# A change to a kernel

A Trainium2 kernel in raw Bass. Each change is traced through the code before it is run; then its result is given, and at the end why.

## The inputs

From the reference program:

~~~python
kernel_name = 'mk_hybrid_d1_jaxref_r8_972ff3'
~~~

The reference program's inputs, by name, type and shape:

~~~text
L0_attn_a_query: float32 [4, 512, 128]
L0_attn_a_W_qkv: float32 [384, 128]
L0_attn_a_b_qkv: float32 [384]
L0_attn_a_W_out: float32 [128, 128]
L0_attn_a_b_out: float32 [128]
L0_attn_a_weight_q: float32 [16, 3, 8]
L0_attn_a_weight_v: float32 [16, 3, 8]
L0_attn_b_Wq: float32 [128, 128]
L0_attn_b_bq: float32 [128]
L0_attn_b_Wk: float32 [128, 128]
L0_attn_b_bk: float32 [128]
L0_attn_b_Wv: float32 [128, 128]
L0_attn_b_bv: float32 [128]
L0_attn_b_Wo: float32 [128, 128]
L0_attn_b_bo: float32 [128]
L0_attn_b_Ws: float32 [16, 128]
L0_attn_b_bs: float32 [16]
L0_ffn_Wg: float32 [128, 8]
L0_ffn_W1: float32 [8, 128, 256]
L0_ffn_W2: float32 [8, 256, 128]
~~~

## The kernel

This version passes the check below. Parts that the changes do not touch are left out, as marked.

~~~python
from contextlib import ExitStack
import concourse.bass as bass
from concourse import mybir
F32 = mybir.dt.float32
F16 = mybir.dt.float16
BF16 = mybir.dt.bfloat16
ALU = mybir.AluOpType
ACT = mybir.ActivationFunctionType
AX_X = mybir.AxisListType.X
P = 128
B, L, D = 4, 512, 128
T = L // P
H, DH = 16, 8
GROUPS, HG = 4, 4
E, HID = 8, 256
HALVES = HID // P
# ... lines 17 to 23 stand in the diff
KG0, KS0 = L, L + N_GLOBAL
PAIR_KEYS, TOP_KEYS = slice(L, L + 2 * N_GLOBAL), slice(L + 2 * N_GLOBAL, L + 2 * N_GLOBAL + K_TOP)
SPREADS = HG + HG // 2
TAKEN = -3.0e38
OFF = -1.0e30
SHIFT = 24
LOCAL, GLOBAL, TOP = range(3)
BANDS = [(0, 16, 0), (16, 32, 1), (32, 64, 2), (64, 128, None)]
GPAIR = 2
UNITS_Q = HG * (T + 1) + HG // GPAIR
GLOBAL_W, TOP_W = HG * T, HG * T + HG // GPAIR
UNITS = HG * T + HG + HG // 2
ROWS = T + 2
# ... lines 37 to 39 left out
SCORE_RING = 3
PART = DH + 1
NG = B * GROUPS
# ... lines 43 to 45 left out
    def link(self, ins):
        self.n += 1
        ins.then_inc(self.sem, 1)
        self.eng.wait_ge(self.sem, self.n)
# ... lines 50 to 74 left out
def row_of(unit):
    g, u = divmod(unit, UNITS)
    return g * ROWS + min(u // HG, T + 1)
NORM_AT, KV_AT, AGAIN_AT = 9, 13, 20
# ... lines 79 to 85 stand in the diff
IN_RING, Y_RING = 8, 4
# ... lines 87 to 91 left out
        self.tag, self.first, self.count = tag, first, count
# ... lines 93 to 101 left out
LATE = Wave("late", 0, 3)
PAIRS = EARLY.first * E
NT_EARLY, NT = EARLY.nt, LATE.nt
# ... lines 105 to 108 left out
TABLE_PAIR = {11: (0, 1), 12: (2,)}
# ... lines 110 to 117 stand in the diff
NORMS_C = {(0, 4): 2, (0, 7): 3}
# ... lines 119 to 131 left out
ROUTES = {(8, 7): 0, (12, 7): 1, (14, 6): 2}
# ... lines 133 to 139 stand in the diff
    for a in range(2, B):
        step = n + 1 - A_PERIOD * (a - 2)
        if (a, step) != (2, 0) and 0 <= step < 7:
            yield step, a
def shared_bank_uses():
    order = [("qk", 0), ("qk", 1), ("kv", 0), ("again", 0)]
    for g in range(NG):
        at = {NORM_AT: ("norm", g - 1)} if g else {KV_ONE: ("kv", 1)}
        if g + 2 < NG:
            at[qk_at(g)], at[KV_AT] = ("qk", g + 2), ("kv", g + 2)
# ... lines 150 to 156 stand in the diff
            if (g, u) in ROUTES:
                at[u] = ("route", ROUTES[g, u])
# ... lines 159 to 171 left out
    middle, last = first + (TILES_BESIDE[m] + 1) // 2, first + TILES_BESIDE[m]
# ... lines 173 to 177 left out
def build(nc, x, w_qv, w_out, haar, haar_inv, chan, rows, w_gate, w1, w2, w_qkv, w_s, w_o,
          ident, band_q, band_k, tri, iota, tie, kshift, out):
    ctx = ExitStack()
    with ctx:
        def sb(name, shape, dt=F32):
            return ctx.enter_context(nc.sbuf_tensor(name, shape, dt))
# ... lines 184 to 186 left out
        WOUT = sb("WOUT", [P, D])
# ... lines 188 to 200 stand in the diff
        BANDK = sb("BANDK", [P, 2, P], BF16)
        POS = sb("POS", [P, T, P])
        BANDK32, TRI32 = (POS[:, 2 * n:2 * n + 2, :].rearrange("p t s -> p (t s)") for n in range(2))
        SUM2 = sb("SUM2", [P, T * HG, DH])
        IOTA32 = SUM2[:, :, :].rearrange("p n d -> p (n d)")
        IDB = sb("IDB", [P, P], BF16)
        IDH = sb("IDH", [P, P], F16)
        TRI = sb("TRI", [P, 2, P], BF16)
        IOTA = sb("IOTA", [P, P], BF16)
        TIE = sb("TIE", [P, E, E])
        KSH = sb("KSH", [P, 3])
        WPROD = sb("WPROD", [P, 3])
        BQV = sb("BQV", [P, 2])
        HALF = sb("HALF", [P, T])
        ZERO = sb("ZERO", [P, 1])
        MEAN_C = sb("MEAN_C", [P, 2, T])
        X = sb("X", [P, B * T, D])
        XNT_ALL = sb("XNT_ALL", [P, B * L])
        COMB = sb("COMB", [P, B * T, E])
        QKV = sb("QKV", [P, B * T, 3 * D])
# ... lines 221 to 227 left out
        HXT = sb("HXT", [P, L])
        QS = sb("QS", [P, L])
        VS = sb("VS", [P, L])
        PR = sb("PR", [P, L])
# ... lines 232 to 235 left out
        GP = sb("GP", [P, T, E])
# ... lines 237 to 253 stand in the diff
        KZ_LATER = [[sb(f"KZ{n}{i}", [P, L]) for i in range(HG)] for n in "BC"]
        KZ = [[r[:, :].bitcast(F16) for r in (QS, VS, PR, HXT)],
              *([r[:, :].bitcast(F16) for r in later] for later in KZ_LATER)]
        VSEL = [sb(f"VSEL{n}", [P, HG, SLOT]) for n in range(3)]
# ... lines 258 to 277 left out
        GW, GK, GS = (small[:, n * T * E:(n + 1) * T * E].rearrange("p (t e) -> p t e", t=T) for n in range(3))
# ... lines 279 to 295 stand in the diff
        XROW["early"] = early[:, 0:2 * EARLY.jt * ROW_W].rearrange("p (k j c) -> p k j c", k=2, j=EARLY.jt)
# ... lines 297 to 300 left out
        early = early[:, (2 + Y_RING) * P:]
# ... lines 302 to 307 stand in the diff
        UP_BANK, DOWN_BANK = BANK[0:2], BANK[2:4]
# ... lines 309 to 312 left out
        MISC = BANK[7]
# ... lines 314 to 328 stand in the diff
        S = {n: sem(n) for n in names}
        F = [{n: sem(f"ffn{f}_{n}") for n in ("up", "relu", "square", "square_act", "down", "acc")}
             for f in range(2)]
        R = {w.tag: {n: sem(f"{w.tag}_{n}") for n in
# ... lines 333 to 337 left out
        Y_OUT = {w.tag: [R[w.tag][f"y_out{n}"] for n in range(Y_RING)] for w in (EARLY, LATE)}
# ... lines 339 to 348 stand in the diff
        def free(*use):
            return USES[use]
        def seq(b):
            return slice(b * T, (b + 1) * T)
        def cols(b, t=None):
            return slice(b * L, (b + 1) * L) if t is None else slice(b * L + t * P, b * L + (t + 1) * P)
# ... lines 355 to 369 left out
        def norm_tile(n, b, t):
# ... lines 371 to 375 left out
                return XN[("c", "c", "g", "t")[b]][:, t, :]
# ... lines 377 to 384 stand in the diff
        @block.sync
        def _(sp):
            sp.dma_start(X[:, seq(0), :], x[:, seq(0), :]).then_inc(S["x0_in"], 16)
            sp.dma_start(X[:, seq(1), :], x[:, seq(1), :]).then_inc(S["x1_in"], 16)
# ... lines 389 to 391 left out
            for dst, src in ((ROW[:, :], rows), (WOUT[:, :], w_out),
                             (HINV[:, :], haar_inv), (IDENT[:, :], ident), (WG[:, :], w_gate),
                             (TIE[:, :, :], tie)):
                sp.dma_start(dst, src).then_inc(S["first_in"], 16)
            for b in range(2, B):
# ... lines 397 to 404 stand in the diff
# ... lines 405 to 416 left out
            def spread_top(g):
# ... lines 418 to 423 stand in the diff
# ... lines 424 to 445 left out
            sp.wait_ge(S["a_x1"], B)
            for n in range(NT_EARLY):
                if n % READ == 0:
                    read = tile_numbers(EARLY, n)
# ... lines 450 to 455 stand in the diff
            results(EARLY)
# ... lines 457 to 462 stand in the diff
                sp.wait_ge(S["misc_free"], free("kv", g) + 1)
                spread_top(g)
            sp.wait_ge(R["late"]["table"], 1)
            sp.wait_ge(R["late"]["scattered"], 16 * 2 * LATE.jt)
# ... lines 467 to 486 left out
        def _(pool):
            steps = Steps(pool, S["pool_step"])
# ... lines 489 to 504 left out
            def stacks(b):
                qst, kst = QST[b % 2], KST[b % 2]
                q, k = heads(QKV[:, seq(b), 0:D]), heads(QKV[:, seq(b), D:2 * D])
                if b >= 2:
                    pool.wait_ge(S["misc_full"], full("again", (b - 1) * GROUPS - 1))
                    nc.gpsimd.memset(qst[:, :, :, SHIFT:SHIFT + 3], 0.0)
# ... lines 511 to 530 stand in the diff
                pool.wait_ge(S["att_done"], g)
                link(nc.gpsimd.tensor_tensor(VG[64:128, b, :], VG[64:128, b, :], ROW[64:128, 3 * D:4 * D], ALU.add))
                nc.gpsimd.tensor_tensor(x, x, ROW[:, D:4 * D].unsqueeze(1).to_broadcast([P, T, 3 * D]), ALU.add).then_inc(S["c_bias"], 1)
            def global_values(b):
# ... lines 535 to 537 left out
                pair = vgz[:, :, :].rearrange("p (m two) c -> p m two c", two=2)
# ... lines 539 to 553 stand in the diff
                c = g % GROUPS * HG * DH
                o = AT[:, :, c:c + HG * DH].rearrange("p t (i d) -> p t i d", i=HG)
                two = SUM2[:, :, :].rearrange("p (t i) d -> p t i d", t=T)
                third = NRM[:, :, 2, :].rearrange("p (t i) d -> p t i d", t=T)
                nc.gpsimd.tensor_tensor(o, two, third, ALU.add).then_inc(S["att_done"], 1)
# ... lines 559 to 586 left out
# ... lines 587 to 593 stand in the diff
            nc.gpsimd.tensor_copy(IDB[:, :], IDENT[:, :])
            nc.gpsimd.tensor_copy(IDH[:, :], IDENT[:, :]).then_inc(S["consts_ready"], 1)
# ... lines 596 to 618 left out
# ... lines 619 to 634 stand in the diff
                        with_bias(a, 4).then_inc(S["t_xb"], 1)
                b = g // GROUPS
                for a in range(WAVE):
                    if (g, a) in ((6, 0), (10, 1), (13, 2)):
# ... lines 639 to 659 stand in the diff
            attended(NG - 1)
# ... lines 661 to 665 left out
        def _(act):
# ... lines 667 to 694 left out
            def c_turned(c):
# ... lines 696 to 698 left out
                else:
                    act.wait_ge(S["c_t"], c + 1)
                    nc.scalar.copy(XNT_ALL[:, cols(c)], turn_bank(c)[:, :]).then_inc(S["c_t_s"], 1)
            def scores_out(w):
                if w:
                    act.wait_ge(S["misc_full"], full("score"))
# ... lines 705 to 712 stand in the diff
                    nc.scalar.activation(ATT[:, :], MISC[:, :], ACT.Copy, scale=1.0 / 3.0).then_inc(S["misc_free"], 1)
                elif k == 2:
                    act.wait_ge(S["misc_full"], full("tail", b, 2))
# ... lines 716 to 801 left out
            def value_first_parts(b):
                if b >= 2:
                    act.wait_ge(S["pv_done"], (b - 1) * GROUPS * ROWS)
                elif b == 0:
# ... lines 806 to 812 stand in the diff
                last = zero(st[:].rearrange("p t h c -> p (t h c)").bitcast(F32))
            last.then_inc(S["act_zero1"], 1)
# ... lines 815 to 884 left out
            for g in range(NG):
                b = g // GROUPS + 1
                for u in range(UNITS):
# ... lines 888 to 899 left out
# ... lines 900 to 906 stand in the diff
                    kind, *which = C_AT.get((g, u - 1), ("none",))
# ... lines 908 to 938 left out
        def _(dve):
# ... lines 940 to 1016 left out
            def table(w, part):
# ... lines 1018 to 1035 left out
                else:
                    link(nc.vector.tensor_tensor(ts, tile, ts, ALU.subtract))
# ... lines 1038 to 1049 stand in the diff
            def row_numbers(w):
# ... lines 1051 to 1106 left out
            def tail(b, k):
# ... lines 1108 to 1116 left out
                elif k == 3:
                    dve.wait_ge(S["misc_full"], full("tail", b, 3))
                    gate_differences(MISC[:, 0:T * E].rearrange("p (t e) -> p t e", t=T), S["misc_free"])
# ... lines 1120 to 1154 stand in the diff
                qst, h = QST[g // GROUPS % 2], g % GROUPS * HG + i
                dve.wait_ge(S["p1_done"], v + 1)
                if t < T:
                    lo, hi = key_range(t)
# ... lines 1159 to 1182 left out
            def maxima(units):
                for v in units:
                    g, w = divmod(v, UNITS_Q)
                    maximum(g, w)
# ... lines 1187 to 1256 left out
            for i in range(NT_EARLY):
# ... lines 1258 to 1294 stand in the diff
                        row_numbers(LATE)
                    if (g, u) in SLOTS_AT:
# ... lines 1297 to 1299 left out
                        dve.wait_ge(S["misc_free"], free("route", a) + 1)
                        places_of_rows(LATE, a)
                    if (g, u) in TABLE_STEPS:
# ... lines 1303 to 1312 stand in the diff
                        tail(NORMS[g, u], 2)
# ... lines 1314 to 1320 stand in the diff
# ... lines 1321 to 1353 left out
        def _(pe):
# ... lines 1355 to 1495 left out
            def keep_busy(bank, n):
                zeros = W12[:, E, :].bitcast(F16)
                for _ in range(n):
                    mm(bank[:, :], zeros[:, 0:P], zeros[:, 0:L], start=True, stop=True)
            def transpose_again(g):
# ... lines 1501 to 1523 stand in the diff
                if v >= SCORE_RING:
                    pe.wait_ge(S["max_done"], v - SCORE_RING + 1)
                bank = P1_BANK[v % SCORE_RING]
                q, k = QT1[g % 2], KZ[g % 3][i]
                if t < T:
                    if w == 0:
                        pe.wait_ge(S["misc_free"], free("qk", g) + 1)
                        pe.wait_ge(KEYS_IN[g % 2], spread_done(g))
                    lo, hi = key_range(t)
                    last = mm(bank[:, 0:(hi - lo) * P], q[:, t * P:(t + 1) * P], k[:, lo * P:hi * P], start=True, stop=True)
                elif t == T:
                    if i == 0:
                        pe.wait_ge(TOP_KEYS_IN[g % 2], top_spread_done(g))
                    for s in range(T):
                        last = mm(bank[:, s * K_TOP:(s + 1) * K_TOP], q[:, s * P:(s + 1) * P], k[:, TOP_KEYS], start=True, stop=True)
                else:
                    for s in range(T):
                        last = mm(bank[:, s * GPAIR * N_GLOBAL:(s + 1) * GPAIR * N_GLOBAL], q[:, s * P:(s + 1) * P], k[:, PAIR_KEYS],
                                  start=True, stop=True)
                last.then_inc(S["p1_done"], 1)
# ... lines 1544 to 1564 left out
            def pv(g, r):
# ... lines 1566 to 1571 stand in the diff
                for n in range(HG):
                    h = g % GROUPS * HG + n
                    out_n = OUT_BANK[32 * n:32 * n + 32, :]
                    if r < T:
                        pt = PT[(u + n) % PT_RING]
                        lo, hi = key_range(r)
# ... lines 1578 to 1586 left out
            def norm(g):
# ... lines 1588 to 1591 left out
                last.then_inc(S["misc_full"], 1)
            def sel_scores(w):
# ... lines 1594 to 1611 stand in the diff
# ... lines 1612 to 1624 left out
            keep_busy(UP_BANK[1], 2)
# ... lines 1626 to 1632 stand in the diff
                b, e = divmod(n, E)
# ... lines 1634 to 1685 left out
            pe.wait_ge(R["early"]["tile_y"], NT_EARLY)
            pe.wait_ge(S["c_stored"], 2 * (T + 1))
# ... lines 1688 to 1706 stand in the diff
# ... lines 1707 to 1710 left out
            for g in range(NG):
                for u in range(UNITS):
# ... lines 1713 to 1722 left out
# ... lines 1723 to 1729 stand in the diff
                    elif kind == "score":
                        sel_scores(1)
# ... lines 1732 to 1740 stand in the diff
                        a = ROUTES[g, u]
# ... lines 1742 to 1752 stand in the diff
# ... lines 1753 to 1777 left out
                    pe.wait_ge(R["late"]["tile_y"], NT)
# ... lines 1779 to 1800 left out
    chan = np.zeros((P, 10), f32)
# ... lines 1802 to 1807 left out
    w_s = np.zeros((D, SLOT), f32)
# ... lines 1809 to 1817 left out
    band_q = np.concatenate([np.where(j < i, OFF, 0), 0 * i, np.where(j > i, OFF, 0)], 1).astype(f32)
# ... lines 1819 to 1822 left out
    kshift = np.zeros((P, 3), f32)
# ... lines 1824 to 1845 left out
~~~

## The check

Each version is built for the chip and then run in the instruction-level simulator with its race detector on. The run must end, and the outputs must be finite and agree with the reference within bounds. A version can fail by a data race, a semaphore race, a deadlock, NaN or inf, wrong values, a read of memory that it has not written, or a refusal by the build. The simulator fills memory that was never written with NaN and refuses most reads of bytes that still belong to an earlier tile.

## Change 1, to the kernel above

~~~diff
--- before.py
+++ after.py
@@ -17,7 +17,12 @@
 N_GLOBAL = 64
 K_TOP = L // 4
 ROUNDS = K_TOP // 8
+PICKS = 3 * ROUNDS - 1
+REST = 16 * (11 + P // H)
+LH = L // 2
 SLOT = 32
+K_W = SLOT // 2
+KV_W = K_W + DH
 LN_EPS = 1e-5
 SCALE = float(1.0 / (DH ** 0.5))
 KW = L + N_GLOBAL + K_TOP
@@ -79,7 +84,7 @@
 KV_ONE = 2
 PAIR = 2
 ROWS_SEL = PAIR * SLOT
-MORE_ROUNDS = {(g, u) for g in range(1, 5) for u in (1, 4, 7, 11, 12, 17, 20)} | {(5, u) for u in (1, 2, 3, 5)}
+MORE_ROUNDS = {(g, u) for g in range(1, 5) for u in range(0, UNITS, 2)} | {(5, u) for u in (0, 2, 4)}
 A_PERIOD = 3
 LANE_BEFORE = {2: 0, 3: 2}
 GATE_SPREAD = ((0, 1, 2, 3, 4, 5),)
@@ -110,8 +115,8 @@
 C_PAIR = 8
 ZERO_PAIR = {2: (1, 0), 3: (1, 1), 4: (1, 2), 5: (1, 3), 6: (0, 0), 7: (0, 1), 8: (0, 2), 9: (0, 3)}
 C_TILE, SCORES_TILE, QKV_TILE, QK_TILE, VALUE_TILE = 2, 3, 7, {5: 0, 6: 1}, 4
-ROUNDS_TILE = {i: 1 + (i + 1) % 2 if i < 13 else 2 for i in range(4, NT_EARLY - 1)}
-VALUES_TILE = {7: (0, 1), 11: (2,), 15: (3,)}
+ROUNDS_TILE = {i: 2 if i < 12 else 3 for i in range(4, NT_EARLY - 1)}
+ROWS_TILE, STORE_TILE = 7, 12
 C_AT = {(0, 11): ("turn", 2), (0, 16): ("turn", 3), (0, 18): ("score",),
         (1, 6): ("qkv", 2, 0), (1, 17): ("qkv", 2, 1), (2, 6): ("qkv", 2, 2), (2, 17): ("qkv", 2, 3),
         (3, 6): ("qkv", 3, 0), (3, 17): ("qkv", 3, 1), (4, 6): ("qkv", 3, 2), (6, 7): ("qkv", 3, 3)}
@@ -133,7 +138,7 @@
 SLOTS_AT = {(8, 8): 0, (12, 8): 1, (14, 7): 2}
 TABLE_STEPS = {(14, 11): 0, (14, 14): 1, (14, 17): 2}
 SCATTERS = {9: (0, range(0, 4)), 10: (0, range(4, 8)), 13: (1, range(0, 8)), 14: (2, range(0, 8))}
-SEL_GROUP, SEL_AT, POS_AT = 5, 7, 11
+SEL_GROUP, SEL_AT = 5, 7
 def a_steps(n):
     if n < 2:
         yield 5 + n, 1
@@ -150,7 +155,7 @@
         if g + 1 < NG:
             at[AGAIN_AT] = ("again", g + 1)
         if g == SEL_GROUP:
-            at[SEL_AT], at[POS_AT] = ("sel",), ("pos",)
+            at[SEL_AT] = ("sel",)
         for u in range(UNITS):
             if (g, u) in TAILS:
                 at[u] = ("tail", *TAILS[g, u])
@@ -188,13 +193,15 @@
         HAAR = sb("HAAR", [P, P])
         HINV = sb("HINV", [P, P])
         CHAN = sb("CHAN", [P, 10])
+        BS = sb("BS", [P, 2])
+        PLACE = sb("PLACE", [P, B * H])
         ROW = sb("ROW", [P, 5 * D])
         WG = sb("WG", [P, E])
         W12 = sb("W12", [P, E + 1, HID + HALVES * D])
         W1 = W12[:, 0:E, 0:HID]
         W2 = W12[:, 0:E, HID:].rearrange("p e (h d) -> p e h d", h=HALVES)
         WQKV = sb("WQKV", [P, 3 * D])
-        WS = sb("WS", [P, SLOT])
+        WS = sb("WS", [P, SLOT + H])
         WO = sb("WO", [P, D])
         IDENT = sb("IDENT", [P, P])
         BANDQ = sb("BANDQ", [P, 3 * P])
@@ -237,17 +244,23 @@
         GT = sb("GT", [P, T, E, E])
         GQ = sb("GQ", [P, T, E, E])
         GR = sb("GR", [P, T, E])
-        SC = sb("SC", [P, L])
-        SW = sb("SW", [P, L])
-        M8 = sb("M8", [P, 8])
-        SEL = sb("SEL", [P, T, P], BF16)
+        SC = sb("SC", [P, LH])
+        SW = sb("SW", [P, LH])
+        BEST = sb("BEST", [P, 2, K_TOP])
+        FOUND = sb("FOUND", [P, K_TOP], mybir.dt.uint32)
+        TSEB = sb("TSEB", [P, 2, K_TOP])
+        HALF_B = sb("HALF_B", [P, 2, PAIR, H])
+        FIRST_HALF = sb("FIRST_HALF", [P, PAIR, H])
+        TOKEN = sb("TOKEN", [P, PAIR, H])
+        CHOSEN = sb("CHOSEN", [P, B * H], mybir.dt.uint32)
         QST = [sb(f"QST{n}", [P, T, H, SLOT], F16) for n in range(2)]
         KST = [sb(f"KST{n}", [P, T, H, SLOT], F16) for n in range(2)]
         V32 = [sb(f"V32{n}", [P, T, H, SLOT]) for n in range(2)]
-        VR = sb("VR", [P, T, H, DH])
-        V3 = [sb(f"V3{n}", [P, T, H, 3, DH], BF16) for n in range(2)]
+        KV = sb("KV", [P, T, H, KV_W])
+        GOT = [sb(f"GOT{n}", [P, HG, KV_W]) for n in range(2)]
+        GOT_K = [sb(f"GOT_K{n}", [P, HG, K_W]) for n in range(2)]
         VGZ = [sb(f"VGZ{n}", [P, H, SLOT]) for n in range(2)]
-        OH = [sb(f"OH{n}", [P, HG, T, P], BF16) for n in range(2)]
+        ROOM = [sb(f"ROOM{n}", [P, 2 * L]) for n in range(2)]
         QT1 = [sb(f"QT1{n}", [P, L], F16) for n in range(2)]
         QT2 = [sb(f"QT2{n}", [P, L], F16) for n in range(2)]
         KALL = [sb(f"KALL{n}", [P, KW], F16) for n in range(2)]
@@ -279,17 +292,16 @@
         NTE, FIRST, LAST, COUNT = (small[:, P + n * E:P + (n + 1) * E] for n in range(4))
         TE, TS = (small[:, 2 * P + n * NT:2 * P + (n + 1) * NT] for n in range(2))
         QKV_A, QKV_B = (QKV[:, lo:hi, :].rearrange("p n c -> p (n c)") for lo, hi in ((0, LATE.jt), (LATE.jt, B * T)))
-        OH_FREE = [oh[:].rearrange("p h t q -> p (h t q)").bitcast(F32) for oh in OH]
         XROW = {"late": QKV_A[:, 0:2 * LATE.jt * ROW_W].rearrange("p (k j c) -> p k j c", k=2, j=LATE.jt)}
         QKV_A = QKV_A[:, 2 * LATE.jt * ROW_W:]
         YST = {"late": [QKV_A[:, n * D:(n + 1) * D] for n in range(Y_RING)]}
         XTS = {"late": [QKV_B[:, IN_RING * ROW_W + n * P:IN_RING * ROW_W + (n + 1) * P] for n in range(2)]}
         TR = {"late": [QKV_A[:, Y_RING * P + n * HID:Y_RING * P + (n + 1) * HID] for n in range(2)]}
         XT_IN = {"late": [QKV_B[:, n * ROW_W:(n + 1) * ROW_W] for n in range(IN_RING)]}
-        TH = {"late": [OH_FREE[0][:, n * HID:(n + 1) * HID] for n in range(2)]}
+        TH = {"late": [ROOM[0][:, n * HID:(n + 1) * HID] for n in range(2)]}
         WST = {"late": [*KZ_LATER[0], *KZ_LATER[1]]}
         YB = {"late": [[r.rearrange("p (t d) -> p t d", t=T) for r in pair]
-                       for pair in ((QS[:, :], VS[:, :]), (PR[:, :], HXT[:, :]), (OH_FREE[1][:, 0:L], OH_FREE[1][:, L:2 * L]))]}
+                       for pair in ((QS[:, :], VS[:, :]), (PR[:, :], HXT[:, :]), (ROOM[1][:, 0:L], ROOM[1][:, L:2 * L]))]}
         early = QKV[:, EARLY.first * T:B * T, :].rearrange("p n c -> p (n c)")
         YB["early"] = [[early[:, n * L:(n + 1) * L].rearrange("p (t d) -> p t d", t=T) for n in (2 * b, 2 * b + 1)]
                        for b in range(EARLY.count)]
@@ -302,6 +314,7 @@
         TR["early"], TH["early"] = ([early[:, n * HID:(n + 1) * HID] for n in (k, k + 1)] for k in (0, 2))
         WST["early"] = [OS, AT[:, :, :].rearrange("p t d -> p (t d)"),
                         *(xb[:, :, :].rearrange("p t d -> p (t d)") for xb in XB), *RELU]
+        KV_ROWS = nc.dram_tensor("kv_rows", [B * L * H, KV_W], F32)
         XS = {w.tag: nc.dram_tensor("xs_" + w.tag, [w.slots, ROW_W], F32) for w in (EARLY, LATE)}
         YT = {w.tag: nc.dram_tensor("yt_" + w.tag, [2 * w.jt * P, D], F32) for w in (EARLY, LATE)}
         BANK = [ctx.enter_context(nc.psum_tensor(f"BANK{n}", [P, 512], F32)) for n in range(8)]
@@ -314,15 +327,15 @@
         T_BANK = {"early": BANK[0], "late": BANK[4]}
         U_BANK = {"early": BANK[1:3], "late": BANK[5:7]}
         D_BANK = {"early": BANK[3:5], "late": BANK[3:4]}
-        PLACE_BANK, IDLE_BANK = BANK[1], BANK[2]
+        IDLE_BANK = BANK[2]
         CHAIN_BANK = [BANK[4:7], (BANK[2], BANK[3], BANK[7])]
         MISC16 = MISC[:, :].bitcast(F16)
         names = """x0_in haar_in first_in x1_in x_in rest_in bias_ready consts_ready
             a_mv a_rstd a_xn a_haar a_haar_s a_qv a_q_s a_prod a_coef a_coef_s a_back a_xb a_x1
             g_mv g_rstd g_xn g_t g_t_s g_logit g_sub g_exp g_comb
             c_mv c_rstd c_xn c_t c_t_s c_qkv c_stored c_bias
-            sel_score sel_score_s sel_mask sel_t sel_t_s sel_pos sel_done
-            zero_ready act_zero0 act_zero1 act_zero2 heads_zero keys_in0 keys_in1 top_keys_in0 top_keys_in1 stack stack_hi value_hi stack_v onehot onehot_dve p1_done max_done
+            sel_score sel_score_s sel_found sel_t sel_done
+            zero_ready act_zero0 act_zero1 act_zero2 heads_zero keys_in0 keys_in1 top_keys_in0 top_keys_in1 stack stack_hi value_hi stack_v kv_ready kv_stored got0 got1 got_k p1_done max_done
             misc_full misc_free p2_done exp_done pv_done out_s att_done
             route x_sum
             t_xb t_mv t_rstd t_xn t_exp t_comb stored dve_step pool_step""".split()
@@ -339,10 +352,13 @@
         Y_IN = {w.tag: [R[w.tag][f"y_in{b}"] for b in range(w.count)] for w in (EARLY, LATE)}
         KEYS_IN = [S["keys_in0"], S["keys_in1"]]
         TOP_KEYS_IN = [S["top_keys_in0"], S["top_keys_in1"]]
+        GOT_IN = [S["got0"], S["got1"]]
         USES = shared_bank_uses()
         def spread_done(g):
             return 16 * SPREADS * (g // 2 + 1)
         def top_spread_done(g):
+            return 16 * HG * (g // 2 + 1)
+        def got_done(g):
             return 16 * HG * (g // 2 + 1)
         def full(*use):
             return USES[use] + 1
@@ -377,8 +393,6 @@
             return XROW["late"][:, 0, b * T + t, 0:D] if b < WAVE else XN["t"][:, t, :]
         def score_bank(w):
             return MISC
-        def sel_columns(w):
-            return slice(w * ROWS_SEL, (w + 1) * ROWS_SEL)
         def heads(x):
             return x.rearrange("p t (h d) -> p t h d", h=H)
         block = ctx.enter_context(nc.Block())
@@ -397,8 +411,9 @@
                 sp.dma_start(X[:, seq(b), :], x[:, seq(b), :]).then_inc(S["x_in"], 16)
             for dst, src in ((W1, w1), (W2, w2), (WQKV[:, :], w_qkv),
                              (BANDK32[:, :], band_k), (TRI32[:, :], tri), (IOTA32[:, :], iota),
-                             (WS[:, :], w_s), (WO[:, :], w_o), (BANDQ[:, :], band_q),
-                             (KSH[:, :], kshift)):
+                             (WS[:, 0:SLOT], w_s), (WO[:, :], w_o), (BANDQ[:, :], band_q),
+                             (KSH[:, :], kshift), (WS[:, SLOT:SLOT + H], w_s[:, 0:H]),
+                             *((BS[r:r + H, :], chan[r // SLOT * SLOT:r // SLOT * SLOT + H, 8:10]) for r in range(0, P, H))):
                 sp.dma_start(dst, src).then_inc(S["rest_in"], 16)
             sp.wait_ge(S["act_zero1"], 1)
             for w, reps in ((EARLY, 20), (LATE, 36)):
@@ -418,6 +433,10 @@
                 for i in range(HG):
                     r = slice(32 * i, 32 * i + 32)
                     sp.dma_start(KZ[g % 3][i][r, TOP_KEYS], KALL[g % 2][r, KS0:KW]).then_inc(TOP_KEYS_IN[g % 2], 16)
+            def store_rows(b):
+                sp.wait_ge(S["kv_ready"], b + 1)
+                rows_b = KV_ROWS[b * L * H:(b + 1) * L * H, :].rearrange("(t p h) c -> p t (h c)", t=T, p=P)
+                sp.dma_start(rows_b, KV[:, :, :, :].rearrange("p t h c -> p t (h c)")).then_inc(S["kv_stored"], 16)
             def tile_numbers(w, n):
                 _, read = nc.values_load_multi_w_load_instructions(
                     TABLE[0:1, n:min(n + READ, w.nt)], engines=[mybir.EngineType.SP], min_val=0, max_val=E * w.jt,
@@ -450,6 +469,8 @@
                 if n == HG:
                     sp.wait_ge(F[0]["square_act"], PAIRS)
                 tile_load(EARLY, n, read[n % READ])
+                if n == STORE_TILE:
+                    store_rows(0)
             sp.wait_ge(S["misc_free"], free("qk", 0) + 1)
             sp.wait_ge(S["heads_zero"], 3)
             spread(0)
@@ -457,6 +478,8 @@
             sp.wait_ge(S["misc_free"], free("qk", 1) + 1)
             spread(1)
             for g in range(NG):
+                if g % GROUPS == GROUPS - 1 and g // GROUPS + 1 < B:
+                    store_rows(g // GROUPS + 1)
                 if g >= 2:
                     sp.wait_ge(S["misc_free"], free("qk", g) + 1)
                     spread(g)
@@ -511,20 +534,11 @@
                 pool.wait_ge(S["stack_hi"], b + 1)
                 nc.gpsimd.tensor_tensor(qst[:, :, :, 2 * DH:3 * DH], q, qst[:, :, :, 0:DH], ALU.subtract)
                 nc.gpsimd.tensor_tensor(kst[:, :, :, DH:2 * DH], k, kst[:, :, :, 0:DH], ALU.subtract).then_inc(S["stack"], 1)
-            def value_part(b, part):
-                v3 = V3[b % 2]
-                v = heads(QKV[:, seq(b), 2 * D:3 * D])
-                if part == 0:
-                    pool.wait_ge(S["value_hi"], b + 1)
-                elif part == 1:
-                    link(nc.gpsimd.tensor_tensor(VR[:, :, :, :], v, v3[:, :, :, 0, :], ALU.subtract))
-                elif part == 2:
-                    link(nc.gpsimd.tensor_copy(v3[:, :, :, 1, :], VR[:, :, :, :]))
-                else:
-                    nc.gpsimd.tensor_tensor(v3[:, :, :, 2, :], VR[:, :, :, :], v3[:, :, :, 1, :], ALU.subtract)
-            def values(b):
-                for part in range(4):
-                    value_part(b, part)
+            def key_rows(b):
+                pool.wait_ge(S["stack"], b + 1)
+                pool.wait_ge(S["value_hi"], b + 1)
+                kst = KST[b % 2][:].rearrange("p t h c -> p (t h c)").bitcast(F32).rearrange("p (n c) -> p n c", c=K_W)
+                nc.gpsimd.tensor_copy(KV[:, :, :, 0:K_W].rearrange("p t h c -> p (t h) c"), kst).then_inc(S["kv_ready"], 1)
             def qkv_bias(b, g):
                 pool.wait_ge(S["misc_free"], free("qkv", b, T - 1) + 1)
                 x = QKV[:, seq(b), :]
@@ -539,15 +553,24 @@
                 link(nc.gpsimd.tensor_copy(pair[0:64, :, 0, 2 * PART:2 * PART + DH], even))
                 nc.gpsimd.tensor_copy(pair[64:128, :, 1, 2 * PART:2 * PART + DH], odd).then_inc(S["stack_v"], 1)
                 pool.wait_ge(S["stack_v"], b + 1)
-            def onehot(g, parts=range(HG)):
-                if g >= 2 and 0 in parts:
+            def gather(g):
+                if g % GROUPS == 0:
+                    pool.wait_ge(S["kv_stored"], 16 * (g // GROUPS + 1))
+                if g >= 2:
+                    pool.wait_ge(S["got_k"], g - 1)
+                for i in range(HG):
+                    c = g * HG + i
+                    nc.gpsimd.indirect_dma_start(
+                        GOT[g % 2][:, i, :], None, KV_ROWS[:, :], bass.IndirectOffsetOnAxis(ap=CHOSEN[:, c:c + 1], axis=0),
+                        bounds_check=B * L * H - 1, oob_is_err=False).then_inc(GOT_IN[g % 2], 16)
+            def gathered(g):
+                pool.wait_ge(GOT_IN[g % 2], got_done(g))
+                if g >= 3:
+                    pool.wait_ge(S["pv_done"], (g - 3) * ROWS + T + 1)
+                if g >= 2:
                     pool.wait_ge(S["misc_full"], full("kv", g - 2))
-                for i in parts:
-                    c = g // GROUPS * SLOT + g % GROUPS * HG + i
-                    for t in range(T):
-                        last = nc.gpsimd.tensor_scalar(OH[g % 2][:, i, t, :], IOTA[:, :], POS[:, t, c:c + 1], None, ALU.is_equal)
-                if HG - 1 in parts:
-                    last.then_inc(S["onehot"], 1)
+                nc.gpsimd.tensor_copy(VSEL[g % 3][:, :, PART:PART + DH], GOT[g % 2][:, :, K_W:K_W + DH])
+                nc.gpsimd.tensor_copy(GOT_K[g % 2][:, :, :], GOT[g % 2][:, :, 0:K_W]).then_inc(S["got_k"], 1)
             def attended(g):
                 pool.wait_ge(S["misc_free"], free("norm", g) + 1)
                 link(nc.gpsimd.tensor_tensor(SUM2[:, :, :], NRM[:, :, 0, :], NRM[:, :, 1, :], ALU.add))
@@ -587,7 +610,7 @@
             rstd("a", 2)
             rstd("g", 0)
             rstd("g", 1)
-            pool.wait_ge(S["rest_in"], 160)
+            pool.wait_ge(S["rest_in"], REST)
             nc.gpsimd.tensor_copy(BANDK[:, :, :], BANDK32[:, :].rearrange("p (s i) -> p s i", s=2))
             nc.gpsimd.tensor_copy(TRI[:, :, :], TRI32[:, :].rearrange("p (s i) -> p s i", s=2))
             nc.gpsimd.tensor_copy(IOTA[:, :], IOTA32[:, :])
@@ -619,16 +642,19 @@
             rstd("c", 1)
             for n in range(NT_EARLY):
                 tile_out(EARLY, n)
-                for part in VALUES_TILE.get(n, ()):
-                    value_part(0, part)
+                if n == ROWS_TILE:
+                    key_rows(0)
             for slot in range(Y_RING):
                 pool.wait_ge(Y_OUT["early"][slot], 16 * slot_count(EARLY, slot))
             global_values(0)
-            pool.wait_ge(S["onehot_dve"], 1)
-            onehot(1)
+            pool.wait_ge(S["sel_done"], 1)
+            gather(0)
+            gather(1)
             rstd("c", 2)
             rstd("c", 3)
-            onehot(2)
+            gathered(0)
+            gathered(1)
+            gather(2)
             for g in range(NG):
                 if g == 1:
                     for a in range(2):
@@ -639,21 +665,22 @@
                         rstd("t", a)
                 if g % GROUPS == 2 and b and b + 1 < B:
                     with_bias(b + 1, 4).then_inc(S["t_xb"], 1)
-                if g in (SEL_GROUP, NG - GROUPS):
+                if g + 2 < NG:
+                    gathered(g + 2)
+                if g:
                     attended(g - 1)
                 if g == SEL_GROUP:
-                    pool.wait_ge(S["misc_free"], free("pos") + 1)
-                if g + 3 < NG:
-                    onehot(g + 3)
-                if g and g not in (SEL_GROUP, NG - GROUPS):
-                    attended(g - 1)
+                    pool.wait_ge(S["sel_done"], 2)
+                if g + 3 < NG and (g + 3) % GROUPS:
+                    gather(g + 3)
                 if g in BIAS_C:
                     qkv_bias(BIAS_C[g], g)
                 if g % GROUPS == 0 and b + 1 < B:
                     stacks(b + 1)
-                if g % GROUPS == 1 and b + 1 < B:
-                    values(b + 1)
+                    key_rows(b + 1)
                     global_values(b + 1)
+                if g + 3 < NG and (g + 3) % GROUPS == 0:
+                    gather(g + 3)
                 if g in SCATTERS:
                     for n in SCATTERS[g][1]:
                         scatter(LATE, SCATTERS[g][0], n)
@@ -705,8 +732,8 @@
                     act.wait_ge(S["sel_t"], w)
                 else:
                     act.wait_ge(S["sel_score"], 1)
-                nc.scalar.activation(SC[0:ROWS_SEL, :], MISC[0:ROWS_SEL, :], ACT.Identity,
-                                     bias=CHAN[0:ROWS_SEL, 8:9]).then_inc(S["misc_free" if w else "sel_score_s"], 1)
+                nc.scalar.activation(SC[0:ROWS_SEL, 0:LH], MISC[0:ROWS_SEL, 0:LH], ACT.Identity,
+                                     bias=BS[0:ROWS_SEL, 0:1]).then_inc(S["misc_free" if w else "sel_score_s"], 1)
             def tail(b, k):
                 if k == 0:
                     act.wait_ge(S["misc_full"], full("tail", b, 0))
@@ -806,7 +833,9 @@
                     act.wait_ge(S["c_stored"], T + 1)
                 v = heads(QKV[:, seq(b), 2 * D:3 * D])
                 nc.scalar.copy(V32[b % 2][:, :, :, 0:DH], v)
-                nc.scalar.copy(V3[b % 2][:, :, :, 0, :], v).then_inc(S["value_hi"], 1)
+                if b:
+                    act.wait_ge(S["kv_stored"], 16 * b)
+                nc.scalar.copy(KV[:, :, :, K_W:K_W + DH], v).then_inc(S["value_hi"], 1)
             act.wait_ge(S["zero_ready"], 1)
             zero(W12[:, E, :]).then_inc(S["act_zero0"], 1)
             for st in (*QST, *KST):
@@ -900,7 +929,6 @@
                     if u == 8 and b < B:
                         if g % GROUPS == 0:
                             stack_first_parts(b)
-                        elif g % GROUPS == 1:
                             value_first_parts(b)
                     if (g, u - 1) in TAILS:
                         tail(*TAILS[g, u - 1])
@@ -1038,12 +1066,14 @@
                     link(nc.vector.scalar_tensor_tensor(out=ts, in0=te, scalar=float(w.jt), in1=ts, op0=ALU.mult, op1=ALU.add))
                     nc.vector.tensor_scalar(TABLE[:, 0:w.nt], ts, float(E * w.jt), None, ALU.min).then_inc(R[w.tag]["table"], 1)
             def routing_constants():
-                dve.wait_ge(S["rest_in"], 160)
+                dve.wait_ge(S["rest_in"], REST)
                 scratch = GT[:, :, :, :].rearrange("p t e f -> p (t e f)")[:, 0:P]
                 for w in (EARLY, LATE):
                     nc.vector.tensor_scalar(EBASE[w.tag][:, :], IOTA32[:, 0:E], float(w.region), -float(w.region + 1), ALU.mult, ALU.add)
                 nc.vector.tensor_scalar(K128[:, :], IOTA32[:, 0:LATE.jt], float(P), -float(P), ALU.mult, ALU.add)
                 nc.vector.tensor_scalar(TILEI[:, :], IOTA32[:, 0:NT], -1.0, None, ALU.add)
+                for b in range(B):
+                    nc.vector.tensor_scalar(PLACE[:, b * H:(b + 1) * H], IOTA32[:, 0:H], float((b * L + LH) * H - 1), None, ALU.add)
                 link(nc.vector.tensor_tensor(scratch, IDENT[:, :], IOTA32[:, :], ALU.mult))
                 link(nc.vector.reduce_sum(PIDX[:, :], scratch, AX_X))
                 link(nc.vector.tensor_scalar(PIDX[:, :], PIDX[:, :], -float(P + 1 + UNUSED), None, ALU.add))
@@ -1120,35 +1150,50 @@
                 elif k == 4:
                     gate("t", b)
             taken = [0, 0]
-            def rounds(w, halves):
-                sc, sw, m8 = SC[0:ROWS_SEL, :], SW[0:ROWS_SEL, :], M8[0:ROWS_SEL, :]
-                for n in range(taken[w], taken[w] + halves):
+            def picks(w, count):
+                sc, sw = SC[0:ROWS_SEL, 0:LH], SW[0:ROWS_SEL, 0:LH]
+                for n in range(taken[w], min(taken[w] + count, PICKS)):
+                    k, step = divmod(n, 3)
                     if n == 0 and w:
                         dve.wait_ge(S["misc_free"], free("score") + 1)
                     elif n == 0:
                         dve.wait_ge(S["sel_score_s"], 1)
-                    src = sc if n < 2 else sw
-                    if n % 2 == 0:
-                        link(nc.vector.max(m8, src))
+                    src = sw if k else sc
+                    best, found = BEST[0:ROWS_SEL, 0, 8 * k:8 * k + 8], FOUND[0:ROWS_SEL, 8 * k:8 * k + 8]
+                    if step == 0:
+                        link(nc.vector.max(best, src))
+                    elif step == 1:
+                        link(nc.vector.max_index(found, best, src))
                     else:
-                        link(nc.vector.match_replace(out=sw, in_to_replace=m8, in_values=src, imm_value=TAKEN))
-                taken[w] += halves
-            def mask(w):
-                assert taken[w] == 2 * ROUNDS
-                nc.vector.tensor_scalar(SC[0:ROWS_SEL, :], SW[0:ROWS_SEL, :], TAKEN, None, ALU.is_equal).then_inc(S["sel_mask"], 1)
-            def marks(bank):
-                return nc.vector.tensor_copy(SEL[:, :, 0:ROWS_SEL], bank[:, 0:T * ROWS_SEL].rearrange("p (t s) -> p t s", t=T))
-            def places(w, bank):
-                return nc.vector.tensor_tensor(POS[:, :, sel_columns(w)], bank[:, 0:T * ROWS_SEL].rearrange("p (t s) -> p t s", t=T),
-                                               SEL[:, :, 0:ROWS_SEL], ALU.mult)
-            def gathered_kv(g):
+                        link(nc.vector.match_replace(out=sw, in_to_replace=best, in_values=src, imm_value=TAKEN))
+                taken[w] = min(taken[w] + count, PICKS)
+            def both_orders(w):
+                assert taken[w] == PICKS
+                best, tseb = BEST[0:ROWS_SEL, :, :], TSEB[0:ROWS_SEL, :, :]
+                link(nc.vector.tensor_copy(best[:, 1, :], FOUND[0:ROWS_SEL, :]))
+                nc.vector.tensor_copy(tseb, best[:, :, ::-1]).then_inc(S["sel_found"], 1)
+            def row_choice(w, bank, freed):
+                view = bank[:, 0:4 * ROWS_SEL].rearrange("p (n s f h) -> p n s f h", n=4, s=PAIR, f=2)
+                places = slice(PAIR * w * H, PAIR * (w + 1) * H)
+                link(nc.vector.tensor_copy(HALF_B[:, :, :, :], view[:, 2:4, :, 1, :]))
+                nc.vector.tensor_tensor(FIRST_HALF[:, :, :], view[:, 0, :, 0, :], HALF_B[:, 0, :, :], ALU.is_ge)
+                last = nc.vector.tensor_tensor(TOKEN[:, :, :], view[:, 1, :, 0, :], HALF_B[:, 1, :, :], ALU.subtract)
+                if freed:
+                    last.then_inc(S["misc_free"], 1)
+                    dve.wait_ge(S["misc_free"], free("sel") + 1)
+                else:
+                    link(last)
+                link(nc.vector.scalar_tensor_tensor(out=TOKEN[:, :, :], in0=TOKEN[:, :, :], scalar=-float(LH), in1=FIRST_HALF[:, :, :],
+                                                    op0=ALU.add, op1=ALU.mult))
+                link(nc.vector.tensor_tensor(TOKEN[:, :, :], TOKEN[:, :, :], HALF_B[:, 1, :, :], ALU.add))
+                nc.vector.scalar_tensor_tensor(out=CHOSEN[:, places], in0=TOKEN[:, :, :].rearrange("p s h -> p (s h)"), scalar=float(H),
+                                               in1=PLACE[:, places], op0=ALU.mult, op1=ALU.add).then_inc(S["sel_done"], 1)
+            def chosen_keys(g):
                 dve.wait_ge(S["misc_full"], full("kv", g))
                 if g >= 2:
                     dve.wait_ge(TOP_KEYS_IN[g % 2], top_spread_done(g - 2))
-                nc.vector.tensor_scalar(KALL[g % 2][:, KS0:KW], MISC[:, 0:K_TOP], KSH[:, TOP:TOP + 1], None, ALU.add)
-                nc.vector.reduce_sum(VSEL[g % 3][:, :, PART:PART + DH],
-                                     MISC[:, K_TOP:K_TOP + HG * 3 * DH].rearrange("p (i s d) -> p i d s", i=HG, s=3),
-                                     AX_X).then_inc(S["misc_free"], 1)
+                nc.vector.tensor_scalar(KALL[g % 2][:, KS0:KW], MISC16[:, 0:K_TOP], KSH[:, TOP:TOP + 1], None,
+                                        ALU.add).then_inc(S["misc_free"], 1)
             def maximum(g, w):
                 i, t = q_unit(g, w)
                 v = g * UNITS_Q + w
@@ -1258,37 +1303,30 @@
                 early_id(i)
                 if QKV_TILE <= i < QKV_TILE + T + 1:
                     c_add(1, i - QKV_TILE)
-                rounds(0, ROUNDS_TILE.get(i, 0))
-            rounds(0, 2 * ROUNDS - taken[0])
-            mask(0)
+                picks(0, ROUNDS_TILE.get(i, 0))
+            picks(0, PICKS)
+            both_orders(0)
             maxima(range(0, 3))
             dve.wait_ge(S["sel_t"], 1)
-            marks(BANK[0]).then_inc(S["sel_t_s"], 1)
+            row_choice(0, BANK[0], False)
             maxima(range(3, 7))
-            dve.wait_ge(S["sel_pos"], 1)
-            places(0, PLACE_BANK).then_inc(S["sel_done"], 1)
-            dve.wait_ge(S["sel_done"], 1)
-            for i in range(HG):
-                for t in range(T):
-                    last = nc.vector.tensor_scalar(OH[0][:, i, t, :], IOTA[:, :], POS[:, t, i:i + 1], None, ALU.is_equal)
-            last.then_inc(S["onehot_dve"], 1)
-            maxima(range(7, 10))
-            gathered_kv(0)
             for a in range(EARLY.first, B):
                 add_experts(EARLY, a)
                 dve.wait_ge(S["x_sum"], a - EARLY.first + 1)
                 stats("c", a)
-            maxima(range(10, UNITS_Q))
+            maxima(range(7, 14))
+            chosen_keys(0)
+            maxima(range(14, UNITS_Q))
             maxima(range(UNITS_Q, UNITS_Q + FIRST_LEAD))
             for g in range(NG):
                 for u in range(UNITS):
                     maxima(scored_beside(g, u))
                     if (g, u) in MORE_ROUNDS:
-                        rounds(1, 1)
-                        if taken[1] == 2 * ROUNDS:
-                            mask(1)
+                        picks(1, 1)
+                        if taken[1] == PICKS:
+                            both_orders(1)
                     if g == 0 and u == KV_ONE + 1:
-                        gathered_kv(1)
+                        chosen_keys(1)
                     if (g, u) == (7, 1):
                         dve.wait_ge(S["stack"], WAVE)
                         dve.wait_ge(S["stack_v"], WAVE)
@@ -1303,10 +1341,7 @@
                         table(LATE, TABLE_STEPS[g, u])
                     if (g, u) == (SEL_GROUP, SEL_AT + 1):
                         dve.wait_ge(S["misc_full"], full("sel"))
-                        marks(MISC).then_inc(S["misc_free"], 1)
-                    if (g, u) == (SEL_GROUP, POS_AT + 1):
-                        dve.wait_ge(S["misc_full"], full("pos"))
-                        places(1, MISC).then_inc(S["misc_free"], 1)
+                        row_choice(1, MISC, True)
                     if (g, u) in GATES:
                         gate_part("t", *GATES[g, u])
                     if (g, u) in NORMS:
@@ -1314,7 +1349,7 @@
                     if u == NORM_AT + 1 and g:
                         divide(g - 1)
                     if u == KV_AT + 1 and g + 2 < NG:
-                        gathered_kv(g + 2)
+                        chosen_keys(g + 2)
                     if (g, u - 1) in TAILS:
                         a, k = TAILS[g, u - 1]
                         if k != 2:
@@ -1501,23 +1536,11 @@
                 pe.wait_ge(S["max_done"], (g + 1) * UNITS_Q)
                 pe.wait_ge(S["misc_free"], free("again", g))
                 transpose_stack(MISC16[:, 0:L], QST[g // GROUPS % 2], g).then_inc(S["misc_full"], 1)
-            def gather_kv(g):
-                pe.wait_ge(S["stack_v"], g // GROUPS + 1)
-                if g == 0:
-                    pe.wait_ge(S["onehot_dve"], 1)
-                else:
-                    pe.wait_ge(S["onehot"], g)
+            def turn_keys(g):
+                pe.wait_ge(S["got_k"], g + 1)
                 pe.wait_ge(S["misc_free"], free("kv", g))
-                par, c = g // GROUPS % 2, g % GROUPS * HG
-                for t in range(T):
-                    for i in range(HG):
-                        mm(MISC[32 * i:32 * i + 32, 0:K_TOP], KST[par][:, t, c + i, :], OH[g % 2][:, i, t, :],
-                           start=(t == 0), stop=(t == T - 1))
-                for i in range(HG):
-                    for t in range(T):
-                        last = mm(MISC[:, K_TOP + i * 24:K_TOP + (i + 1) * 24], OH[g % 2][:, i, t, :],
-                                  V3[par][:, t, c + i, :, :].rearrange("p s d -> p (s d)"), start=(t == 0), stop=(t == T - 1))
-                last.then_inc(S["misc_full"], 1)
+                chosen = GOT_K[g % 2][:, :, :].rearrange("p h c -> p (h c)").bitcast(F16)
+                nc.tensor.transpose(MISC16[:, 0:K_TOP], chosen, IDH[:, :]).then_inc(S["misc_full"], 1)
             def p1(g, w):
                 i, t = q_unit(g, w)
                 v = g * UNITS_Q + w
@@ -1566,6 +1589,8 @@
                 count = HG // 2 if r == T + 1 else HG
                 u = g * UNITS + r * HG
                 pe.wait_ge(S["exp_done"], u + count)
+                if r == T:
+                    pe.wait_ge(S["got_k"], g + 1)
                 if r == 0 and g:
                     pe.wait_ge(S["out_s"], g)
                 par = g // GROUPS % 2
@@ -1594,18 +1619,16 @@
                 if w:
                     pe.wait_ge(S["misc_free"], free("score"))
                 for s in range(PAIR):
-                    last = mm(MISC[SLOT * s:SLOT * (s + 1), :], WS[:, :], XNT_ALL[:, cols(PAIR * w + s)], start=True, stop=True)
+                    x0 = (PAIR * w + s) * L
+                    for f in range(2):
+                        last = mm(MISC[SLOT * s:SLOT * (s + 1), 0:LH], WS[:, f * H:f * H + SLOT], XNT_ALL[:, x0 + f * LH:x0 + (f + 1) * LH],
+                                  start=(f == 0), stop=(f == 1))
                 last.then_inc(S["misc_full" if w else "sel_score"], 1)
-            def sel_marks(bank):
-                for t in range(T):
-                    last = nc.tensor.transpose(bank[:, t * ROWS_SEL:(t + 1) * ROWS_SEL], SC[0:ROWS_SEL, t * P:(t + 1) * P],
-                                               IDENT[0:ROWS_SEL, 0:ROWS_SEL])
-                return last
-            def sel_places(bank):
-                for t in range(T):
-                    for s in range(t + 1):
-                        last = mm(bank[:, t * ROWS_SEL:(t + 1) * ROWS_SEL], TRI[:, 0 if s == t else 1, :], SEL[:, s, 0:ROWS_SEL],
-                                  start=(s == 0), stop=(s == t))
+            def turn_orders(bank):
+                for n, rows_n in enumerate((BEST, TSEB)):
+                    for k in range(2):
+                        lo = (2 * n + k) * ROWS_SEL
+                        last = nc.tensor.transpose(bank[:, lo:lo + ROWS_SEL], rows_n[0:ROWS_SEL, k, :], IDENT[0:ROWS_SEL, 0:ROWS_SEL])
                 return last
             pe.wait_ge(S["act_zero0"], 1)
             keep_busy(UP_BANK[1], 9)
@@ -1626,7 +1649,7 @@
             a_step(5, 0)
             keep_busy(UP_BANK[1], 2)
             a_step(6, 0)
-            pe.wait_ge(S["rest_in"], 160)
+            pe.wait_ge(S["rest_in"], REST)
             s = F[0]
             up(s, 0, 0, 0)
             for n in range(PAIRS):
@@ -1688,19 +1711,15 @@
             for w in range(0, 3):
                 p1(0, w)
             keep_busy(IDLE_BANK, 6)
-            pe.wait_ge(S["sel_mask"], 1)
-            sel_marks(BANK[0]).then_inc(S["sel_t"], 1)
-            for w in range(3, 7):
+            pe.wait_ge(S["sel_found"], 1)
+            turn_orders(BANK[0]).then_inc(S["sel_t"], 1)
+            for w in range(3, 14):
                 p1(0, w)
-            keep_busy(IDLE_BANK, 2)
-            pe.wait_ge(S["sel_t_s"], 1)
-            sel_places(PLACE_BANK).then_inc(S["sel_pos"], 1)
-            for w in range(7, 10):
-                p1(0, w)
-            keep_busy(IDLE_BANK, 10)
-            gather_kv(0)
-            keep_busy(IDLE_BANK, 8)
-            for w in range(10, UNITS_Q):
+                keep_busy(IDLE_BANK, 1)
+            keep_busy(IDLE_BANK, 4)
+            turn_keys(0)
+            keep_busy(IDLE_BANK, 4)
+            for w in range(14, UNITS_Q):
                 p1(0, w)
                 keep_busy(IDLE_BANK, 1)
             keep_busy(IDLE_BANK, 4)
@@ -1723,7 +1742,7 @@
                     if u == qk_at(g) and g + 2 < NG:
                         transpose_qk(g + 2)
                     if g == 0 and u == KV_ONE:
-                        gather_kv(1)
+                        turn_keys(1)
                     kind, *which = C_AT.get((g, u), ("none",))
                     if kind == "turn":
                         c_turn(*which)
@@ -1732,9 +1751,9 @@
                     elif kind == "qkv":
                         c_qkv(*which)
                     if (g, u) == (SEL_GROUP, SEL_AT):
-                        pe.wait_ge(S["sel_mask"], 2)
+                        pe.wait_ge(S["sel_found"], 2)
                         pe.wait_ge(S["misc_free"], free("sel"))
-                        sel_marks(MISC).then_inc(S["misc_full"], 1)
+                        turn_orders(MISC).then_inc(S["misc_full"], 1)
                     if u == NORM_AT and g:
                         norm(g - 1)
                     if (g, u) in ROUTES:
@@ -1742,11 +1761,8 @@
                         pe.wait_ge(R["late"]["mask"], a + 1)
                         pe.wait_ge(S["misc_free"], free("route", a))
                         route(LATE, a, MISC).then_inc(S["misc_full"], 1)
-                    if (g, u) == (SEL_GROUP, POS_AT):
-                        pe.wait_ge(S["misc_free"], free("pos"))
-                        sel_places(MISC).then_inc(S["misc_full"], 1)
                     if u == KV_AT and g + 2 < NG:
-                        gather_kv(g + 2)
+                        turn_keys(g + 2)
                     if (g, u) in TAILS:
                         tail(*TAILS[g, u])
                     if u == AGAIN_AT and g + 1 < NG:
~~~

### Trace

1. The hunks in order.
   - Constants: PICKS = 47, REST = 16·19 = 304, LH = 256, K_W = 16, KV_W = 24. MORE_ROUNDS and the tile tables change. `("pos",)` leaves the MISC uses.
   - SBUF: BS, PLACE, wider WS, halved SC/SW, BEST, FOUND, TSEB, HALF_B, FIRST_HALF, TOKEN, CHOSEN, KV, GOT, GOT_K, ROOM. M8, SEL, VR, V3 and OH go. DRAM KV_ROWS is added.
   - Semaphores: sel_found, kv_ready, kv_stored, got0/1, got_k in; sel_mask, sel_t_s, sel_pos, onehot, onehot_dve out.
   - SP: nine more loads and `store_rows`.
   - Pool: `key_rows`, `gather`, `gathered` in place of `values` and `onehot`.
   - ACT: scores half as wide; values go to KV.
   - DVE: `picks`, `both_orders`, `row_choice`, `chosen_keys`.
   - PE: `turn_keys`, `turn_orders`, split `sel_scores`, and a got_k wait in `pv`.

2. Loads. The list holds ten original DMAs, one WS tail and eight BS pieces: 19·16 = 304 = REST. The shown waits at 160 (Pool, DVE, PE) all move. ACT reads BS only after `sel_score`, which PE raises after its REST wait.

3. Space. Removed: SC/SW 2048, M8 32, SEL 1024, VR 2048, V3 6144, making 11296 B; ROOM equals OH. Added: 8 + 256 + 64 + 1024 + 512 + 1024 + 256 + 128 + 128 + 256 + 6144 + 768 + 512 = 11080 B. The total shrinks by 216 B.

4. Scores. With f=0, `WS[:, 0:32]` gives rows 0–15 of the slot; with f=1, `WS[:, 16:48]` gives rows 16–31, provided w_s columns 16–31 stay zero (the fill after `np.zeros` is left out). `start=(f == 0)` opens each slot; s=0 and s=1 lie in different quadrants, which the Trainium skill's PSUM page treats as independent groups. Both halves add exact zeros to each other.

5. Picks. Round k uses n = 3k, 3k+1, 3k+2; n=46 is the index step of k=15, so the useless last replace is dropped. For w=1 there are 4·11 + 3 = 47 slots, ending at (5,4), before PE's `sel_found` wait at (5,7). Can SC be overwritten early? ACT waits `sel_t` ≥ 1, raised after BEST is complete. BEST itself is rewritten only after DVE has waited `sel_t`.

6. Merge. Columns are n·64 + s·32 + f·16 + h, matching "(n s f h)". Best[k] against reversed second half [127−k] yields the top 128 of the 256 candidates. TOKEN becomes idx − 256 or the second index; PLACE is (b·512+256)·16 − 1 + IOTA, and K128's formula shows IOTA starting at 1. CHOSEN is therefore (b·512 + token)·16 + h, at most 32767. Each DVE instruction has at most one PSUM tensor input. FIRST_HALF has no link of its own, but the next instruction's increment is awaited before its read.

7. KV rows. "(t p h) c" puts token t·128+p, head h at row token·16+h, agreeing with CHOSEN. Bits: two fp16 values seen as fp32 are NaN or inf only when the high one has exponent 31, which finite stacks do not have. GOT_K viewed as fp16 is [128,128]; its transpose places head i at partitions 32i..32i+31, the old MISC layout. Output and input are both fp16.

8. KV reuse. ACT's `kv_stored` ≥ 16·b precedes its write for batch b, and Pool's key copy waits `value_hi`, so it inherits that. KST rewriting for batches 2 and 3 follows the earlier `kv_stored` waits at (0,8) and (4,8).

9. Moved value read. For b=1, `value_first_parts` has no printed wait and now runs at (0,8). PE waited `c_stored` 2·(T+1) before the first `p1`, and ACT's exps follow those scores, so QKV is complete. For b ≥ 2 `stack_first_parts`, just ahead, needs the same bias result; its wait is left out.

10. GOT. got0 reaches 64 after four DMAs; gather(2) waits got_k ≥ 1, so the counts of two groups never mix. GOT_K is rewritten only after `full("kv", g - 2)`. VSEL waits pv_done (g−3)·6 + 5, which is row T of the previous user.

11. Removed wait: `gather_kv` held PE on `stack_v`, which guards VGZ. Does `pv` still see it? `global_values(b)` ends with Pool waiting `stack_v` ≥ b+1. That precedes gathered(4b) in Pool order: before it for b=0, and in iteration 4(b−1) against 4b−2 afterwards. PE's got_k wait at r = T precedes row T+1. Covered.

12. Removed `sel_t_s`: BANK[0] is read by `row_choice(0)`, whose `sel_done` reaches PE through Pool's got_k before `turn_keys(0)`.

13. Start-up cycle? PE runs p1 3..13, all local since GLOBAL_W = 16, so none needs top keys. DVE takes maxima 3..6, then stats, then 7..13, then `chosen_keys(0)`. Pool's rstd c2 and c3 need those stats only. SP's `store_rows(0)` at tile 12 needs `key_rows(0)` after tile 7, whose `stacks(0)` must precede it; QK_TILE at tiles 5 and 6 suggests so, though the line is left out.

14. Steady state. gathered(g+2) in Pool iteration g must finish for PE (g,13). Iteration 5: gathered(7), attended(4) at DVE (5,10), `sel_done` 2 from (5,8), then gather(8), which needs kv_stored 48. SP iteration 7 follows spread_top(6) from (4,14), and key_rows(2) ran in Pool iteration 4. No cycle. Iterations 6, 10 and 13 call rstd("t") first; a TAILS entry for its statistics later than unit 13 of that group would lock, and those entries are left out.

15. DRAM. gather(3) may be in flight while `store_rows(1)` writes KV_ROWS; neither got1 nor kv_ready orders them. The rows actually read lie in batch 0 and those written in batch 1, so the bytes are disjoint. A detector charging the gather with the whole table would object; nothing printed says it does.

16. Weighing. No printed line leads to a certain failure. The riskiest new access is the indirect read of KV_ROWS, closed by `pool.wait_ge(S["kv_stored"], 16 * (g // GROUPS + 1))` and by disjoint batches. Remaining risks are a whole-tensor view of that read, and the rstd("t") position. The forecast is a pass.

Verdict before the run: it passes the check (chance of passing: 70 in 100).

### Result

The version failed with a data race.

~~~text
RaceCondition: Serialization hazard (Pool instruction with Q7 core 4 reading SBUF partitions 64-79 then Pool instruction with Q7 core 0 reading SBUF partitions 64-79): the earlier instruction completes at semaphore $159 >= 128 and engine Pool has only waited for $159 >= 64 when the current instruction issues; two Q7 cores both reading, or both writing, the same 16 SBUF partitions at the same time can corrupt data and hang the Pool engine (seen on trn2 hardware). Make the Pool engine wait for the earlier instruction's completion before it issues the current one.
Earlier instruction:
I-1594 :  PL DMACopy out=[dt.float32@GOT1_set+72:[[96, 128], [1, 24]]] in=[dt.float32@kv_rows_set:[[24, 32768], [1, 24]], dt.uint32@CHOSEN_set+15:[[64, 128], [1, 1]], R[Pool_val_32767_1592]] queue=qPoolDynamic mode=Copy oob_is_err=False cce_op=AluOpType.bypass single_packet=False ant_dge_precooked=False  update:S[got1]+=16
Current instruction:
I-1603 :  PL TensorCopy wait:S[pool_step]>=23 out=[dt.float32@VGZ1_set+32818:[[512, 64], [64, 8], [1, 8]]] in=[dt.float32@VG_set+32904:[[512, 64], [16, 8], [1, 8]]]  update:S[stack_v]++1
~~~

## Trying a fix

The earlier instruction reads `CHOSEN` column 15 = 3·4 + 3 into `GOT1` at 72 = 3·24: the last DMA of `gather(3)`. It completes at `got1` 128; Pool has waited only 64, in `gathered(1)`. The current one increments `stack_v`: the `pair[64:128]` copy of `global_values(1)`. Starting at partition 64, it reads 64-79 with core 0, while the gather uses core 4. In iteration 0 the added branch `(g + 3) % GROUPS` issues `gather(3)` before `global_values(1)`. That branch also precedes `qkv_bias`, whose `VG[64:128, b, :]` add is exposed likewise. One repair is to leave no gather in flight there. `gathered(g + 2)` already awaits the older one, so issuing `gather(g + 3)` after both suffices; a `got` wait would also do, but would hold Pool.

~~~diff
--- before.py
+++ after.py
@@ -672,6 +672,4 @@
                 if g == SEL_GROUP:
                     pool.wait_ge(S["sel_done"], 2)
-                if g + 3 < NG and (g + 3) % GROUPS:
-                    gather(g + 3)
                 if g in BIAS_C:
                     qkv_bias(BIAS_C[g], g)
@@ -680,5 +678,5 @@
                     key_rows(b + 1)
                     global_values(b + 1)
-                if g + 3 < NG and (g + 3) % GROUPS == 0:
+                if g + 3 < NG:
                     gather(g + 3)
                 if g in SCATTERS:
~~~

Both users of partitions 64-127 now run between `gathered(g + 2)` and `gather(g + 3)`, and their own halves are awaited by `link` and `stack_v` before the next gather. Counts and space stay. Only Pool's `gathered` in the next iteration needs the moved gather, so no new cycle arises. Left-out Pool lines could start at partition 64, and `store_rows(1)` may still overlap `gather(3)` if the detector takes the whole `KV_ROWS` view as read. A pass is likelier than not. Chance of passing: 70 in 100.

The patched version passed the check.

The run confirms that issuing the early in-loop gathers after `qkv_bias` and `global_values(b + 1)` passes; it was not run on a chip. This cures the reported hazard but gives up the gathers' overlap with the Pool work now ahead of them. The `qkv_bias` part was not tested alone, and its exposure, called "exposed likewise", rests on the left-out keys of `BIAS_C`: only an iteration that also issued an early gather could meet it. No further printed place needs mending.

## Why change 1 failed

The rule comes from the message: for a Pool compute instruction the Q7 cores count from the operand's start partition, so an instruction starting at partition 64 puts another core on partitions that an indirect DMA in flight is reading through. The Trainium skill's GPSIMD page adds that consecutive Pool instructions are no barrier between cores. The message calls the overlap corrupting or hanging on trn2, so a chip is exposed.

Before the change the same copy stood in `global_values`, but the printed Pool code had no gathers, and `onehot` worked on whole tiles from partition 0.

The trace in hindsight. Step 11 visited `global_values(b)` only for its `stack_v` wait, and step 10 checked only counts and buffer reuse: "the counts of two groups never mix". No step set a gather in flight beside the Pool compute issued after it, or looked at the start partition of `pair[64:128, ...]`. Step 16 repeated the omission by ranking only KV_ROWS and the rstd("t") position as risks, and its forecast of a pass was wrong. Step 9 is also false where it says that `value_first_parts` has no printed wait for b=1: the `KV` copy waits `kv_stored` ≥ 16, and only the copy into `V32` before it has none. This did not bear on the failure.

Step 15's concern is answered for this checker: the patched version puts no wait between `gather(3)` and `store_rows(1)`, and the run ended without a complaint about the table. The rstd("t") position caused no deadlock either. The sums of steps 2 and 3 (304, 11296, 11080) hold on recount.

To carry over. When indirect DMAs are added to the Pool queue, list each Pool compute instruction that can overlap them, whether issued later, before their completion wait, or earlier and not yet awaited. Look for two different Q7 cores that both read, or both write, the same 16 partitions; an operand starting at partition 64 shifts the core map, and the two instructions need not share a tensor.
